# A change to a kernel

A Trainium2 kernel in Tile for eight cores. Each change is traced through the code before it is run; then its result is given, and at the end why.

## The inputs

From the reference program:

~~~python
kernel_name = 'mk_xattn_ffn_d1_seqx_r4_336b1c'
~~~

The reference program's inputs, by name, type and shape, before any split over the cores:

~~~text
x: bfloat16 [8, 256, 256]
ctx_1024: bfloat16 [8, 256, 256]
L0_xattn_W_q: bfloat16 [256, 256]
L0_xattn_W_k: bfloat16 [256, 256]
L0_xattn_W_v: bfloat16 [256, 256]
L0_xattn_b_v: bfloat16 [256]
L0_xattn_W_o: bfloat16 [256, 256]
L0_xattn_b_o: bfloat16 [256]
L0_ffn_wg: bfloat16 [256, 8]
L0_ffn_w1: bfloat16 [8, 256, 1024]
L0_ffn_b1: bfloat16 [8, 1024]
L0_ffn_w2: bfloat16 [8, 1024, 256]
L0_ffn_b2: bfloat16 [8, 256]
~~~

## The kernel

This version passes the check below.

~~~python
import contextlib
import numpy as np
import ml_dtypes
import concourse.bass as bass
from concourse import mybir
BF = mybir.dt.bfloat16
F32 = mybir.dt.float32
ALU = mybir.AluOpType
ACT = mybir.ActivationFunctionType
AX = mybir.AxisListType
R8 = ("core_a", "core_b", "hbm")
NEG = -1.0e30
C_ID, C_N0, C_N1, C_T0, C_T1, C_US, C_ON, C_IO, C_END = 0, 128, 256, 384, 512, 640, 768, 896, 1152
def input_shard_spec():
    return {"x": (R8, None, None), "ctx_1024": (R8, None, None)}
def _tables():
    p = np.arange(128)[:, None]
    f = np.arange(128)[None, :]
    c = np.zeros((128, C_END), np.float32)
    c[:, C_ID:C_ID + 128] = p == f
    strict = np.where(f < p, 0.0, NEG)
    first = strict.copy()
    first[0, 0] = 0.0
    c[:, C_N0:C_N0 + 128] = first
    c[:, C_N1:C_N1 + 128] = strict
    c[:, C_T0:C_T0 + 128] = first.T
    c[:, C_T1:C_T1 + 128] = strict.T
    c[:, C_US:C_US + 128] = p < f
    c[:, C_ON:C_ON + 128] = 1.0
    c[:, C_IO:C_IO + 256] = np.arange(256)[None, :] - 256.0
    rank = np.zeros((8, 128, 16), np.float32)
    for r in range(8):
        rank[r, :, :r] = 1.0
    rank[:, :, 8] = -(p[:, 0] % 32 == 16).astype(np.float32)
    rank[:, :, 9] = 1e-5
    return c.astype(ml_dtypes.bfloat16), rank
def kernel(tc, ins, outs):
    nc = tc.nc
    out = outs[0]
    V, S, G, T = nc.vector, nc.scalar, nc.gpsimd, nc.tensor
    ctab, rtab = _tables()
    ctab = nc.inline_tensor(ctab, "ctab")
    rtab = nc.inline_tensor(rtab, "rtab")
    with contextlib.ExitStack() as es:
        cp = es.enter_context(tc.tile_pool(name="consts", bufs=1))
        wp = es.enter_context(tc.tile_pool(name="weights", bufs=1))
        ap = es.enter_context(tc.tile_pool(name="acts", bufs=1))
        tp = es.enter_context(tc.tile_pool(name="tmp", bufs=2))
        ps = es.enter_context(tc.tile_pool(name="ps", bufs=1, space=bass.MemoryType.PSUM))
        def big(name, shape=(128, 1024), dt=F32):
            return ps.tile(list(shape), dt, tag="w", bufs=3, name=name)
        def one(name, shape=(128, 512), dt=F32):
            return ps.tile(list(shape), dt, tag="q", bufs=2, name=name)
        S.preload_act_table_set("natural_log_exp_and_others")
        zz = cp.tile([128, 512], BF, name="zz")
        wqp = wp.tile([128, 2, 16, 32], BF, name="wqp")
        wkp = wp.tile([128, 2, 16, 32], BF, name="wkp")
        V.memset(zz[:], 0.0)
        G.memset(wkp[:], 0.0)
        V.memset(wqp[:], 0.0)
        warm = big("warm")
        for i in range(8):
            T.matmul(warm[:, 0:512], lhsT=zz[:, 0:128], rhs=zz[:], start=True, stop=True)
        x_sb = ap.tile([128, 2, 256], BF, name="x_sb")
        c_sb = ap.tile([128, 2, 256], BF, name="c_sb")
        ct = cp.tile([128, C_END], BF, name="ct")
        wraw = {n: wp.tile([128, 2, 256], BF, name="w" + n) for n in "qkvo"}
        ld = lambda n: ins["L0_xattn_W_" + n][:, :].rearrange("(k p) f -> p k f", p=128)
        rt = cp.tile([128, 16], F32, name="rt")
        brow = cp.tile([1, 2, 256], BF, name="brow")
        nc.sync.dma_start(out=x_sb[:], in_=ins["x"][0].rearrange("(a p) d -> p a d", p=128))
        nc.scalar.dma_start(out=c_sb[:], in_=ins["ctx_1024"][0].rearrange("(a p) d -> p a d", p=128))
        nc.sync.dma_start(out=ct[:], in_=ctab[:, :])
        nc.scalar.dma_start(out=wraw["k"][:], in_=ld("k"))
        nc.sync.dma_start(out=wraw["q"][:], in_=ld("q"))
        pid = nc.sync.partition_id()
        nc.sync.dma_start(out=rt[:], in_=rtab[bass.ds(pid, 1), :, :].rearrange("o p r -> (o p) r"))
        nc.sync.dma_start(out=wraw["v"][:], in_=ld("v"))
        nc.sync.dma_start(out=brow[:, 0, :], in_=ins["L0_xattn_b_v"][:].unsqueeze(0))
        nc.sync.dma_start(out=brow[:, 1, :], in_=ins["L0_xattn_b_o"][:].unsqueeze(0))
        nc.sync.dma_start(out=wraw["o"][:], in_=ld("o"))
        wg = wp.tile([128, 2, 8], BF, name="wg")
        nc.sync.dma_start(out=wg[:], in_=ins["L0_ffn_wg"][:, :].rearrange("(k p) e -> p k e", p=128))
        b1raw = cp.tile([64, 128], BF, name="b1raw")
        nc.sync.dma_start(out=b1raw[:], in_=ins["L0_ffn_b1"][:, :].rearrange("e (t p) -> (e t) p", p=128))
        b2sb = cp.tile([8, 256], BF, name="b2sb")
        nc.sync.dma_start(out=b2sb[:], in_=ins["L0_ffn_b2"][:, :])
        w1, w2 = [], []
        for e in range(8):
            a = wp.tile([128, 2, 1024], BF, name=f"w1_{e}")
            b = wp.tile([128, 8, 256], BF, name=f"w2_{e}")
            nc.sync.dma_start(out=a[:], in_=ins["L0_ffn_w1"][e].rearrange("(k p) h -> p k h", p=128))
            nc.sync.dma_start(out=b[:], in_=ins["L0_ffn_w2"][e].rearrange("(k p) h -> p k h", p=128))
            w1.append(a)
            w2.append(b)
        ident = ct[:, C_ID:C_ID + 128]
        ones = ct[:, C_ON:C_ON + 128]
        ustrict = ct[:, C_US:C_US + 128]
        krow, eps = rt[:, 8:9], rt[:, 9:10]
        def mask4(c):
            return ct[:, c:c + 128].unsqueeze(1).to_broadcast([128, 4, 128])
        S.copy(out=wkp[:, :, :, 0:16], in_=wraw["k"][:].rearrange("p k (h c) -> p k h c", c=16))
        G.tensor_scalar(out=wqp[:, :, :, 0:16], in0=wraw["q"][:].rearrange("p k (h c) -> p k h c", c=16), scalar1=0.25, scalar2=None, op0=ALU.mult)
        mpad = ap.tile([128, 2, 16, 32], BF, name="mpad")
        G.memset(mpad[:], 0.0)
        va = ap.tile([128, 2, 16, 17], BF, name="va")
        G.memset(va[:, :, :, 16:17], 1.0)
        mskp = ap.tile([128, 2, 2, 8], BF, name="mskp")
        G.memset(mskp[:], 0.0)
        def ln_tile(src, dst, t, nm, eng):
            st = tp.tile([128, 6], F32, name=f"st{nm}{t}", tag="st")
            mv = tp.tile([128, 2], F32, name=f"mv{nm}{t}", tag="mv")
            rs = tp.tile([128, 1], F32, name=f"rs{nm}{t}", tag="rs")
            V.bn_stats(out=st[:], in_=src[:, t, :])
            V.bn_aggr(out=mv[:], in_=st[:])
            S.activation(out=rs[:], in_=mv[:, 1:2], func=ACT.Ln, bias=eps)
            S.activation(out=rs[:], in_=rs[:], func=ACT.Exp, scale=-0.5)
            eng.tensor_scalar(out=dst[:, t, :], in0=src[:, t, :], scalar1=mv[:, 0:1], scalar2=rs[:], op0=ALU.subtract, op1=ALU.mult)
        def transp_t(src, dst, t, eng, nm):
            w = big(f"tp{nm}{t}", (128, 2, 128), BF)
            for k in range(2):
                T.transpose(w[:, k, :], src[:, t, k * 128:(k + 1) * 128], ident)
            eng(dst[:, :, t * 128:(t + 1) * 128], w[:])
        vcopy = lambda o, i: V.tensor_copy(out=o, in_=i)
        scopy = lambda o, i: S.copy(out=o, in_=i)
        cT = ap.tile([128, 2, 256], BF, name="cT")
        xT = ap.tile([128, 2, 256], BF, name="xT")
        xn = ap.tile([128, 2, 256], BF, name="xn")
        for t in range(2):
            transp_t(c_sb, cT, t, scopy, "c")
        for t in range(2):
            ln_tile(x_sb, xn, t, "1", V)
        kps = big("kps")
        kb = ap.tile([128, 4, 256], BF, name="kb")
        for q in range(4):
            for k in range(2):
                T.matmul(kps[:, q * 256:(q + 1) * 256], lhsT=wkp[:, k, 4 * q:4 * q + 4, :].rearrange("p h c -> p (h c)"), rhs=cT[:, k, :], start=(k == 0), stop=(k == 1))
        for hf in range(2):
            S.activation(out=kb[:, 2 * hf:2 * hf + 2, :].rearrange("p q t -> p (q t)"), in_=kps[:, hf * 512:(hf + 1) * 512], func=ACT.Identity, bias=krow)
        for t in range(2):
            transp_t(xn, xT, t, vcopy, "x")
        qps = [one(f"qps{i}", (128, 2, 256)) for i in range(2)]
        qb = ap.tile([128, 4, 256], BF, name="qb")
        for q in range(4):
            for k in range(2):
                T.matmul(qps[q // 2][:, q % 2, :], lhsT=wqp[:, k, 4 * q:4 * q + 4, :].rearrange("p h c -> p (h c)"), rhs=xT[:, k, :], start=(k == 0 and q % 2 == 0), stop=(k == 1), skip_group_check=True)
        for i in range(2):
            V.tensor_copy(out=qb[:, 2 * i:2 * i + 2, :], in_=qps[i][:])
        vps = big("vps")
        for t in range(2):
            o = vps[:, t * 256:(t + 1) * 256]
            T.matmul(o, lhsT=ones[0:1, :], rhs=brow[:, 0, :], start=True, stop=False)
            for k in range(2):
                T.matmul(o, lhsT=cT[:, k, t * 128:(t + 1) * 128], rhs=wraw["v"][:, k, :], start=False, stop=(k == 1))
        S.copy(out=va[:, :, :, 0:16], in_=vps[:, 0:512].rearrange("p (t h c) -> p t h c", t=2, c=16))
        def scores(nm, lhs, rhs, lt, rt_, jp, mask):
            sp = big(nm)
            for q in range(4):
                for j2 in range(2):
                    j = 2 * jp + j2
                    o = j2 * 512 + q * 128
                    T.matmul(sp[:, o:o + 128], lhsT=lhs[32 * j:32 * j + 32, q, lt * 128:(lt + 1) * 128], rhs=rhs[32 * j:32 * j + 32, q, rt_ * 128:(rt_ + 1) * 128], start=(q == 0 or mask is None), stop=(mask is None), skip_group_check=True)
            if mask is not None:
                for j2 in range(2):
                    T.matmul(sp[:, j2 * 512:(j2 + 1) * 512], lhsT=ident, rhs=mask4(mask), start=False, stop=True, skip_group_check=True)
            return sp
        mx4 = mpad[:].rearrange("p t (q j) c -> p t j q c", j=4)
        mtmp = ap.tile([128, 2, 2, 2, 4], F32, name="mtmp")
        qb2 = ap.tile([128, 4, 256], BF, name="qb2")
        pT = ap.tile([128, 3, 16, 128], BF, name="pT")
        def rmax(dst, sp):
            V.tensor_reduce(out=dst, in_=sp[:].rearrange("p (j q i) -> p j q i", j=2, q=4), axis=AX.X, op=ALU.max)
        def addmax(t, jp, eng):
            P = slice(64 * jp, 64 * jp + 64)
            for q in range(4):
                T.matmul(qps[q // 2][P, q % 2, t * 128:(t + 1) * 128], lhsT=mpad[:, t, 4 * q + 2 * jp:4 * q + 2 * jp + 2, :].rearrange("p h c -> p (h c)"), rhs=ident, start=False, stop=True, skip_group_check=True)
            for i in range(2):
                eng(qb2[P, 2 * i:2 * i + 2, t * 128:(t + 1) * 128], qps[i][P, :, t * 128:(t + 1) * 128])
        def expo(sp, blk, jp):
            S.activation(out=pT[:, blk].rearrange("p (q j) i -> p j q i", j=4)[:, 2 * jp:2 * jp + 2], in_=sp[:].rearrange("p (j q i) -> p j q i", j=2, q=4), func=ACT.Exp)
        def smax1(jp):
            for jt in range(2):
                rmax(mtmp[:, jp, jt], scores(f"s1_{jp}{jt}", qb, kb, 1, jt, jp, C_N1 if jt else None))
            V.tensor_tensor(out=mx4[:, 1, 2 * jp:2 * jp + 2, :, 16], in0=mtmp[:, jp, 0], in1=mtmp[:, jp, 1], op=ALU.max)
        def smax0(jp):
            rmax(mx4[:, 0, 2 * jp:2 * jp + 2, :, 16], scores(f"s0_{jp}", qb, kb, 0, 0, jp, C_N0))
        def sexp1(jp):
            expo(scores(f"t1_{jp}", kb, qb2, 0, 1, jp, None), 1, jp)
            expo(scores(f"t2_{jp}", kb, qb2, 1, 1, jp, C_T1), 2, jp)
        def sexp0(jp):
            expo(scores(f"t0_{jp}", kb, qb2, 0, 0, jp, C_T0), 0, jp)
        smax1(0)
        addmax(1, 0, scopy)
        smax1(1)
        sexp1(0)
        addmax(1, 1, scopy)
        smax0(0)
        sexp1(1)
        addmax(0, 0, scopy)
        smax0(1)
        sexp0(0)
        addmax(0, 1, vcopy)
        sexp0(1)
        b1T = cp.tile([128, 64], F32, name="b1T")
        acc = ap.tile([128, 2, 256], F32, name="acc")
        x2 = ap.tile([128, 2, 256], BF, name="x2")
        x2T = ap.tile([128, 2, 256], BF, name="x2T")
        at = ap.tile([128, 2, 256], BF, name="at")
        aT = ap.tile([128, 2, 256], BF, name="aT")
        rden = ap.tile([128, 2, 16], F32, name="rden")
        lg = ap.tile([128, 2, 8], F32, name="lg")
        mx = ap.tile([128, 2, 8], F32, name="mx")
        for t in (1, 0):
            avp = one(f"avp{t}")
            for j in range(4):
                for q in range(4):
                    h = 4 * q + j
                    o = avp[:, h * 17:h * 17 + 17]
                    if t == 0:
                        T.matmul(o, lhsT=pT[:, 0, h, :], rhs=va[:, 0, h, :], start=True, stop=True)
                    else:
                        T.matmul(o, lhsT=pT[:, 1, h, :], rhs=va[:, 0, h, :], start=True, stop=False)
                        T.matmul(o, lhsT=pT[:, 2, h, :], rhs=va[:, 1, h, :], start=False, stop=True)
            av4 = avp[:, 0:272].rearrange("p (h c) -> p h c", c=17)
            V.reciprocal(out=rden[:, t, :], in_=av4[:, :, 16])
            V.tensor_tensor(out=at[:, t].rearrange("p (h c) -> p h c", c=16), in0=av4[:, :, 0:16], in1=rden[:, t, :].unsqueeze(2).to_broadcast([128, 16, 16]), op=ALU.mult)
            transp_t(at, aT, t, scopy, "a")
            op_ = one(f"op{t}", (128, 256))
            T.matmul(op_[:], lhsT=ones[0:1, :], rhs=brow[:, 1, :], start=True, stop=False)
            for k in range(2):
                T.matmul(op_[:], lhsT=aT[:, k, t * 128:(t + 1) * 128], rhs=wraw["o"][:, k, :], start=False, stop=(k == 1))
            V.tensor_tensor(out=acc[:, t], in0=op_[:], in1=x_sb[:, t], op=ALU.add)
            ln_tile(acc, x2, t, "2", V)
            transp_t(x2, x2T, t, vcopy, "y")
            lps = one(f"lps{t}", (128, 8))
            for k in range(2):
                T.matmul(lps[:], lhsT=x2T[:, k, t * 128:(t + 1) * 128], rhs=wg[:, k, :], start=(k == 0), stop=(k == 1))
            V.tensor_copy(out=lg[:, t], in_=lps[:])
            V.max(out=mx[:, t, :], in_=lg[:, t, :])
        bp = big("bp", (128, 64), BF)
        T.transpose(bp[:], b1raw[:], ident[0:64, 0:64])
        S.copy(out=b1T[:], in_=bp[:])
        m12 = ap.tile([128, 2, 8], BF, name="m12")
        msk = ap.tile([128, 2, 2, 8], BF, name="msk")
        V.tensor_tensor(out=m12[:], in0=lg[:], in1=mx[:, :, 1:2].to_broadcast([128, 2, 8]), op=ALU.is_ge)
        cps = big("cps")
        T.matmul(cps[:, 0:16], lhsT=ustrict, rhs=m12[:].rearrange("p t e -> p (t e)"), start=True, stop=False)
        G.tensor_copy(out=mskp[:, 0, 1, :], in_=m12[:, 0, :])
        T.matmul(cps[:, 0:16], lhsT=ones, rhs=mskp[:, 0].rearrange("p t e -> p (t e)"), start=False, stop=True)
        lsel = ap.tile([128, 2, 8], F32, name="lsel")
        V.scalar_tensor_tensor(out=lsel[:], in0=m12[:], scalar=-256.0, in1=cps[:, 0:16].rearrange("p (t e) -> p t e", t=2), op0=ALU.mult, op1=ALU.add)
        pe_ = ap.tile([128, 2, 8, 128], BF, name="pe_")
        for e in range(8):
            for t in range(2):
                V.tensor_scalar(out=pe_[:, t, e, :], in0=ct[:, C_IO:C_IO + 128], scalar1=lsel[:, t, e:e + 1], scalar2=None, op0=ALU.is_equal)
        xd = ap.tile([128, 8, 2, 128], BF, name="xd")
        for eg in range(2):
            dps = big(f"dps{eg}")
            for m in range(2):
                for t in range(2):
                    T.matmul(dps[:, m * 512:(m + 1) * 512], lhsT=x2[:, t, m * 128:(m + 1) * 128], rhs=pe_[:, t, 4 * eg:4 * eg + 4, :].rearrange("p e s -> p (e s)"), start=(t == 0), stop=(t == 1))
            (scopy if eg else vcopy)(xd[:, 4 * eg:4 * eg + 4].rearrange("p e m s -> p m e s"), dps[:].rearrange("p (m e s) -> p m e s", m=2, e=4))
        V.tensor_tensor(out=msk[:, 0], in0=lg[:], in1=mx[:, :, 0:1].to_broadcast([128, 2, 8]), op=ALU.is_ge)
        V.tensor_tensor(out=msk[:, 1], in0=m12[:], in1=msk[:, 0], op=ALU.subtract)
        G.tensor_copy(out=mskp[:, :, 1, :], in_=msk[:, :, 0, :])
        df = ap.tile([128, 2], F32, name="df")
        V.tensor_tensor(out=df[:], in0=mx[:, :, 1], in1=mx[:, :, 0], op=ALU.subtract)
        rr = ap.tile([128, 2, 2], F32, name="rr")
        S.activation(out=rr[:, 1, :], in_=df[:], func=ACT.Exp)
        g1 = ap.tile([128, 2, 2], F32, name="g1")
        V.tensor_scalar(out=rr[:, 0, :], in0=rr[:, 1, :], scalar1=1.0, scalar2=None, op0=ALU.add)
        V.reciprocal(out=g1[:, 0, :], in_=rr[:, 0, :])
        V.tensor_tensor(out=g1[:, 1, :], in0=g1[:, 0, :], in1=rr[:, 1, :], op=ALU.mult)
        cps2 = one("cps2")
        for t in range(2):
            T.matmul(cps2[:, 0:16], lhsT=ones, rhs=msk[:, :, t, :], start=(t == 0), stop=(t == 1))
        cnt = ap.tile([128, 16], F32, name="cnt")
        V.tensor_copy(out=cnt[:], in_=cps2[:, 0:16])
        call = ap.tile([128, 8, 16], F32, name="call")
        with tc.collective(replica_groups=[list(range(8))], shared_outs=[call[:]], sems=1) as cc:
            (recv,) = cc.sems
            inc = cc.remote_dma_broadcast_einops(call[:], cnt[:], remote_sem=recv, repeat="R p f -> S p R f")
            cc.wait_inc(recv, inc, acquire=[call[:]])
        cps3 = one("cps3")
        T.matmul(cps3[:, 0:32], lhsT=ustrict, rhs=msk[:].rearrange("p k t e -> p (k t e)"), start=True, stop=False)
        T.matmul(cps3[:, 0:32], lhsT=ones, rhs=mskp[:].rearrange("p k t e -> p (k t e)"), start=False, stop=True)
        lp = ap.tile([128, 2, 2, 8], F32, name="lp")
        V.tensor_copy(out=lp[:], in_=cps3[:, 0:32].rearrange("p (k t e) -> p k t e", k=2, t=2))
        cw = ap.tile([128, 8, 16], F32, name="cw")
        G.tensor_tensor(out=cw[:], in0=call[:], in1=rt[:, 0:8].unsqueeze(2).to_broadcast([128, 8, 16]), op=ALU.mult)
        base = ap.tile([128, 16], F32, name="base")
        V.tensor_reduce(out=base[:], in_=cw[:].rearrange("p r c -> p c r"), axis=AX.X, op=ALU.add)
        tot = ap.tile([128, 8], F32, name="tot")
        V.tensor_reduce(out=tot[:], in_=call[:, :, 0:8].rearrange("p r c -> p c r"), axis=AX.X, op=ALU.add)
        G.tensor_tensor(out=base[:, 8:16], in0=base[:, 8:16], in1=tot[:], op=ALU.add)
        vld = ap.tile([128, 2, 2, 8], F32, name="vld")
        G.tensor_tensor(out=vld[:], in0=lp[:], in1=base[:].rearrange("p (k e) -> p k e", k=2).unsqueeze(2).to_broadcast([128, 2, 2, 8]), op=ALU.add)
        V.scalar_tensor_tensor(out=vld[:], in0=vld[:], scalar=512.0, in1=msk[:], op0=ALU.is_lt, op1=ALU.mult)
        G.tensor_tensor(out=vld[:], in0=vld[:], in1=g1[:].unsqueeze(3).to_broadcast([128, 2, 2, 8]), op=ALU.mult)
        gate = ap.tile([128, 2, 8], BF, name="gate")
        G.tensor_tensor(out=gate[:], in0=vld[:, 0], in1=vld[:, 1], op=ALU.add)
        ptb = ap.tile([128, 2, 8, 128], BF, name="ptb")
        for t in range(2):
            pps = big(f"pps{t}", (128, 8, 128), BF)
            for e in range(8):
                T.transpose(pps[:, e, :], pe_[:, t, e, :], ident)
            vcopy(ptb[:, t], pps[:])
        gps = big("gps", (128, 512))
        for e in range(8):
            for t in range(2):
                T.matmul(gps[:, e:e + 1], lhsT=pe_[:, t, e, :], rhs=gate[:, t, e:e + 1], start=(t == 0), stop=(t == 1))
        gs = ap.tile([128, 8], F32, name="gs")
        V.tensor_copy(out=gs[:], in_=gps[:, 0:8])
        gtp = big("gtp", (8, 2, 128), BF)
        for t in range(2):
            T.transpose(gtp[:, t, :], gate[:, t, :], ident)
        gT = ap.tile([8, 2, 128], BF, name="gT")
        V.tensor_copy(out=gT[:], in_=gtp[:])
        comb = one("comb", (128, 2, 256))
        for t in range(2):
            T.matmul(comb[:, t, :], lhsT=gT[:, t, :], rhs=b2sb[:], start=(t == 0), stop=False, skip_group_check=True)
        for e in range(8):
            hps = big(f"h{e}")
            hT = tp.tile([128, 8, 128], BF, name=f"hT{e}", tag="hT")
            for ht in range(8):
                for k in range(2):
                    T.matmul(hps[:, ht * 128:(ht + 1) * 128], lhsT=w1[e][:, k, ht * 128:(ht + 1) * 128], rhs=xd[:, e, k, :], start=(k == 0), stop=(k == 1))
            for ht in range(8):
                bias = b1T[:, e * 8 + ht:e * 8 + ht + 1]
                o, i = hT[:, ht, :], hps[:, ht * 128:(ht + 1) * 128]
                if ht < 4:
                    S.activation(out=o, in_=i, func=ACT.Relu, bias=bias)
                else:
                    V.tensor_scalar(out=o, in0=i, scalar1=bias, scalar2=0.0, op0=ALU.add, op1=ALU.max)
            yps = one(f"y{e}", (128, 256))
            for ht in range(8):
                T.matmul(yps[:], lhsT=hT[:, ht, :], rhs=w2[e][:, ht, :], start=(ht == 0), stop=(ht == 7))
            ysb = tp.tile([128, 256], BF, name=f"ysb{e}", tag="ysb")
            S.activation(out=ysb[:], in_=yps[:], func=ACT.Copy, scale=gs[:, e:e + 1])
            for t in range(2):
                T.matmul(comb[:, t, :], lhsT=ptb[:, t, e, :], rhs=ysb[:], start=False, stop=(e == 7), skip_group_check=True)
        fin = ap.tile([128, 2, 256], BF, name="fin")
        every = ap.tile([128, 8, 512], BF, name="every")
        V.tensor_tensor(out=fin[:], in0=comb[:], in1=acc[:], op=ALU.add)
        with tc.collective(replica_groups=[list(range(8))], shared_outs=[every[:]], sems=1) as cc:
            (recv,) = cc.sems
            inc = cc.remote_dma_broadcast_einops(every[:], fin[:].rearrange("p t d -> p (t d)"), remote_sem=recv, repeat="R p f -> S p R f")
            cc.wait_inc(recv, inc, acquire=[every[:]])
        for r in range(8):
            (nc.sync if r % 2 else nc.scalar).dma_start(out=out[r].rearrange("(a p) d -> p a d", p=128), in_=every[:, r].rearrange("p (a d) -> p a d", a=2))
~~~

## The check

Each version is built for the chip and then run in the instruction-level simulator with its race detector on. The run must end, and the outputs must be finite and agree with the reference within bounds. A version can fail by a data race, a semaphore race, a deadlock, NaN or inf, wrong values, a read of memory that it has not written, or a refusal by the build. The simulator fills memory that was never written with NaN and refuses most reads of bytes that still belong to an earlier tile. Tile gives a tile its slot at its first write; tiles of one tag take their slots in the order in which the code first writes them, while other ready work may be reordered; a deadlock over slots is found when the kernel is built. The race detector takes semaphore waits and drains, with what follows from them, as order. Queue order serves between TensorE's matmuls and transposes, except in the row-tile case below; on another engine it does not order a compute instruction's write after an earlier compute instruction's read, whatever the distance. It also counts as data races, when nothing orders them, two engines on one PSUM bank and 32-partition quadrant, reads included; two matmuls from different row tiles of one tiling mode into one bank and quadrant; and two Pool instructions in which different Q7 cores both read or both write the same 16 partitions, the cores being counted from each operand's start partition. A wait on an engine's compute instruction covers its earlier compute instructions. Most reads of SBUF or PSUM bytes last written under another tensor's name are refused, padding included.

## Change 1, to the kernel above

~~~diff
--- before.py
+++ after.py
@@ -5,12 +5,15 @@
 from concourse import mybir
 BF = mybir.dt.bfloat16
 F32 = mybir.dt.float32
+I32 = mybir.dt.int32
+U32 = mybir.dt.uint32
+ET = mybir.EngineType
 ALU = mybir.AluOpType
 ACT = mybir.ActivationFunctionType
 AX = mybir.AxisListType
 R8 = ("core_a", "core_b", "hbm")
 NEG = -1.0e30
-C_ID, C_N0, C_N1, C_T0, C_T1, C_US, C_ON, C_IO, C_END = 0, 128, 256, 384, 512, 640, 768, 896, 1152
+C_ID, C_N0, C_N1, C_T0, C_T1, C_US, C_ON, C_IO, C_E8, C_END = 0, 128, 256, 384, 512, 640, 768, 896, 1408, 1416
 def input_shard_spec():
     return {"x": (R8, None, None), "ctx_1024": (R8, None, None)}
 def _tables():
@@ -27,7 +30,8 @@
     c[:, C_T1:C_T1 + 128] = strict.T
     c[:, C_US:C_US + 128] = p < f
     c[:, C_ON:C_ON + 128] = 1.0
-    c[:, C_IO:C_IO + 256] = np.arange(256)[None, :] - 256.0
+    c[:, C_IO:C_IO + 512] = np.arange(512)[None, :] - 256.0
+    c[:, C_E8:C_E8 + 8] = np.arange(8)[None, :]
     rank = np.zeros((8, 128, 16), np.float32)
     for r in range(8):
         rank[r, :, :r] = 1.0
@@ -46,7 +50,8 @@
         wp = es.enter_context(tc.tile_pool(name="weights", bufs=1))
         ap = es.enter_context(tc.tile_pool(name="acts", bufs=1))
         tp = es.enter_context(tc.tile_pool(name="tmp", bufs=2))
-        ps = es.enter_context(tc.tile_pool(name="ps", bufs=1, space=bass.MemoryType.PSUM))
+        ps1 = contextlib.ExitStack()
+        ps = ps1.enter_context(tc.tile_pool(name="ps", bufs=1, space=bass.MemoryType.PSUM))
         def big(name, shape=(128, 1024), dt=F32):
             return ps.tile(list(shape), dt, tag="w", bufs=3, name=name)
         def one(name, shape=(128, 512), dt=F32):
@@ -210,6 +215,7 @@
         rden = ap.tile([128, 2, 16], F32, name="rden")
         lg = ap.tile([128, 2, 8], F32, name="lg")
         mx = ap.tile([128, 2, 8], F32, name="mx")
+        idx = ap.tile([128, 2, 8], U32, name="idx")
         for t in (1, 0):
             avp = one(f"avp{t}")
             for j in range(4):
@@ -237,32 +243,77 @@
                 T.matmul(lps[:], lhsT=x2T[:, k, t * 128:(t + 1) * 128], rhs=wg[:, k, :], start=(k == 0), stop=(k == 1))
             V.tensor_copy(out=lg[:, t], in_=lps[:])
             V.max(out=mx[:, t, :], in_=lg[:, t, :])
+            V.max_index(out=idx[:, t, :], in_max=mx[:, t, :], in_values=lg[:, t, :])
         bp = big("bp", (128, 64), BF)
         T.transpose(bp[:], b1raw[:], ident[0:64, 0:64])
         S.copy(out=b1T[:], in_=bp[:])
+        b2p = one("b2p", (128, 2, 8), BF)
+        for m in range(2):
+            T.transpose(b2p[:, m, :], b2sb[:, m * 128:(m + 1) * 128], ident[0:8, 0:8])
+        b2T = cp.tile([128, 2, 8], F32, name="b2T")
+        V.tensor_copy(out=b2T[:], in_=b2p[:])
+        ps1.close()
+        ps = es.enter_context(tc.tile_pool(name="ps2", bufs=1, space=bass.MemoryType.PSUM))
+        def bank(name, tag, bufs, shape=(128, 2, 256), dt=F32):
+            return ps.tile(list(shape), dt, tag=tag, bufs=bufs, name=name)
+        e8 = ct[:, C_E8:C_E8 + 8].unsqueeze(1).unsqueeze(1).to_broadcast([128, 2, 2, 8])
+        i4 = idx[:, :, 0:2].rearrange("p t k -> p k t").unsqueeze(3).to_broadcast([128, 2, 2, 8])
+        msk = ap.tile([128, 2, 2, 8], BF, name="msk")
         m12 = ap.tile([128, 2, 8], BF, name="m12")
-        msk = ap.tile([128, 2, 2, 8], BF, name="msk")
-        V.tensor_tensor(out=m12[:], in0=lg[:], in1=mx[:, :, 1:2].to_broadcast([128, 2, 8]), op=ALU.is_ge)
-        cps = big("cps")
-        T.matmul(cps[:, 0:16], lhsT=ustrict, rhs=m12[:].rearrange("p t e -> p (t e)"), start=True, stop=False)
+        cum = ap.tile([128, 2, 2, 8], BF, name="cum")
+        idf = ap.tile([128, 2, 2], F32, name="idf")
+        V.tensor_copy(out=idf[:], in_=idx[:, :, 0:2].rearrange("p t k -> p k t"))
+        i4 = idf[:].unsqueeze(3).to_broadcast([128, 2, 2, 8])
+        V.tensor_tensor(out=msk[:], in0=e8, in1=i4, op=ALU.is_equal)
+        V.tensor_tensor(out=m12[:], in0=msk[:, 0], in1=msk[:, 1], op=ALU.add)
         G.tensor_copy(out=mskp[:, 0, 1, :], in_=m12[:, 0, :])
-        T.matmul(cps[:, 0:16], lhsT=ones, rhs=mskp[:, 0].rearrange("p t e -> p (t e)"), start=False, stop=True)
+        V.tensor_tensor(out=cum[:], in0=e8, in1=i4, op=ALU.is_gt)
+        G.tensor_copy(out=mskp[:, 1, 1, :], in_=msk[:, 1, 0, :])
+        mskq = ap.tile([128, 2, 8], BF, name="mskq")
+        G.memset(mskq[:, 0, :], 0.0)
+        G.tensor_copy(out=mskq[:, 1, :], in_=msk[:, 0, 0, :])
+        ra = bank("ra", "y", 2, (128, 512))
+        cb = bank("cb", "y", 2, (128, 512))
+        for t in range(2):
+            T.matmul(cb[:, 0:8], lhsT=ones, rhs=m12[:, t, :], start=(t == 0), stop=(t == 1))
+        T.matmul(ra[:, 0:16], lhsT=ustrict, rhs=m12[:].rearrange("p t e -> p (t e)"), start=True, stop=False)
+        T.matmul(ra[:, 0:16], lhsT=ones, rhs=mskp[:, 0].rearrange("p t e -> p (t e)"), start=False, stop=True)
+        ni = ap.tile([1, 16], I32, name="ni")
+        V.tensor_scalar(out=ni[:, 0:8], in0=cb[0:1, 0:8], scalar1=1.0, scalar2=None, op0=ALU.max)
         lsel = ap.tile([128, 2, 8], F32, name="lsel")
-        V.scalar_tensor_tensor(out=lsel[:], in0=m12[:], scalar=-256.0, in1=cps[:, 0:16].rearrange("p (t e) -> p t e", t=2), op0=ALU.mult, op1=ALU.add)
-        pe_ = ap.tile([128, 2, 8, 128], BF, name="pe_")
-        for e in range(8):
+        V.scalar_tensor_tensor(out=lsel[:], in0=m12[:], scalar=-256.0, in1=ra[:, 0:16].rearrange("p (t e) -> p t e", t=2), op0=ALU.mult, op1=ALU.add)
+        why = "counts and prefix sums of the 512 local assignments"
+        for eng, et in ((T, ET.PE), (V, ET.DVE), (S, ET.Activation)):
+            _, nv = nc.values_load_multi_w_load_instructions(ni[0:1, 0:8], [et], min_val=1, max_val=256, skip_runtime_bounds_check_because=why)
+            for g in range(2):
+                eng.move_shape([eng.shape_register(4 * g + i) for i in range(4)], [[(1, nv[4 * g + i])] for i in range(4)])
+            if et != ET.PE:
+                for g in range(2):
+                    eng.move_shape([eng.shape_register(8 + 4 * g + i) for i in range(4)], [[(1, nv[4 * g + i]), (256, 2)] for i in range(4)])
+        for k in range(2):
             for t in range(2):
-                V.tensor_scalar(out=pe_[:, t, e, :], in0=ct[:, C_IO:C_IO + 128], scalar1=lsel[:, t, e:e + 1], scalar2=None, op0=ALU.is_equal)
-        xd = ap.tile([128, 8, 2, 128], BF, name="xd")
-        for eg in range(2):
-            dps = big(f"dps{eg}")
-            for m in range(2):
-                for t in range(2):
-                    T.matmul(dps[:, m * 512:(m + 1) * 512], lhsT=x2[:, t, m * 128:(m + 1) * 128], rhs=pe_[:, t, 4 * eg:4 * eg + 4, :].rearrange("p e s -> p (e s)"), start=(t == 0), stop=(t == 1))
-            (scopy if eg else vcopy)(xd[:, 4 * eg:4 * eg + 4].rearrange("p e m s -> p m e s"), dps[:].rearrange("p (m e s) -> p m e s", m=2, e=4))
-        V.tensor_tensor(out=msk[:, 0], in0=lg[:], in1=mx[:, :, 0:1].to_broadcast([128, 2, 8]), op=ALU.is_ge)
-        V.tensor_tensor(out=msk[:, 1], in0=m12[:], in1=msk[:, 0], op=ALU.subtract)
-        G.tensor_copy(out=mskp[:, :, 1, :], in_=msk[:, :, 0, :])
+                T.matmul(cb[:, 8:16], lhsT=ones, rhs=cum[:, k, t, :], start=(k == 0 and t == 0), stop=(k == 1 and t == 1))
+        for t in range(2):
+            T.matmul(cb[:, 16:32], lhsT=ones, rhs=msk[:, :, t, :], start=(t == 0), stop=(t == 1))
+        T.matmul(ra[:, 16:32], lhsT=ustrict, rhs=msk[:, 0].rearrange("p t e -> p (t e)"), start=True, stop=False)
+        T.matmul(ra[:, 16:32], lhsT=ones, rhs=mskq[:].rearrange("p t e -> p (t e)"), start=False, stop=True)
+        T.matmul(ra[:, 32:48], lhsT=ustrict, rhs=msk[:, 1].rearrange("p t e -> p (t e)"), start=True, stop=False)
+        T.matmul(ra[:, 32:48], lhsT=ones, rhs=mskp[:, 1].rearrange("p t e -> p (t e)"), start=False, stop=True)
+        offc = ap.tile([128, 24], F32, name="offc")
+        V.tensor_copy(out=offc[:], in_=cb[:, 8:32])
+        V.tensor_copy(out=ni[:, 8:16], in_=cb[0:1, 8:16])
+        offv = {}
+        for eng, et in ((V, ET.DVE), (S, ET.Activation)):
+            _, offv[et] = nc.values_load_multi_w_load_instructions(ni[0:1, 8:16], [et], min_val=0, max_val=512, skip_runtime_bounds_check_because=why)
+        cnt = ap.tile([128, 16], F32, name="cnt")
+        G.tensor_copy(out=cnt[:], in_=offc[:, 8:24])
+        call = ap.tile([128, 8, 16], F32, name="call")
+        with tc.collective(replica_groups=[list(range(8))], shared_outs=[call[:]], sems=1) as cc:
+            (recv,) = cc.sems
+            inc = cc.remote_dma_broadcast_einops(call[:], cnt[:], remote_sem=recv, repeat="R p f -> S p R f")
+            cc.wait_inc(recv, inc, acquire=[call[:]])
+        lp = ap.tile([128, 2, 2, 8], F32, name="lp")
+        V.tensor_copy(out=lp[:], in_=ra[:, 16:48].rearrange("p (k t e) -> p k t e", k=2, t=2))
         df = ap.tile([128, 2], F32, name="df")
         V.tensor_tensor(out=df[:], in0=mx[:, :, 1], in1=mx[:, :, 0], op=ALU.subtract)
         rr = ap.tile([128, 2, 2], F32, name="rr")
@@ -271,74 +322,101 @@
         V.tensor_scalar(out=rr[:, 0, :], in0=rr[:, 1, :], scalar1=1.0, scalar2=None, op0=ALU.add)
         V.reciprocal(out=g1[:, 0, :], in_=rr[:, 0, :])
         V.tensor_tensor(out=g1[:, 1, :], in0=g1[:, 0, :], in1=rr[:, 1, :], op=ALU.mult)
-        cps2 = one("cps2")
-        for t in range(2):
-            T.matmul(cps2[:, 0:16], lhsT=ones, rhs=msk[:, :, t, :], start=(t == 0), stop=(t == 1))
-        cnt = ap.tile([128, 16], F32, name="cnt")
-        V.tensor_copy(out=cnt[:], in_=cps2[:, 0:16])
-        call = ap.tile([128, 8, 16], F32, name="call")
-        with tc.collective(replica_groups=[list(range(8))], shared_outs=[call[:]], sems=1) as cc:
-            (recv,) = cc.sems
-            inc = cc.remote_dma_broadcast_einops(call[:], cnt[:], remote_sem=recv, repeat="R p f -> S p R f")
-            cc.wait_inc(recv, inc, acquire=[call[:]])
-        cps3 = one("cps3")
-        T.matmul(cps3[:, 0:32], lhsT=ustrict, rhs=msk[:].rearrange("p k t e -> p (k t e)"), start=True, stop=False)
-        T.matmul(cps3[:, 0:32], lhsT=ones, rhs=mskp[:].rearrange("p k t e -> p (k t e)"), start=False, stop=True)
-        lp = ap.tile([128, 2, 2, 8], F32, name="lp")
-        V.tensor_copy(out=lp[:], in_=cps3[:, 0:32].rearrange("p (k t e) -> p k t e", k=2, t=2))
+        prod = ap.tile([128, 2, 2, 2, 8], F32, name="prod")
+        ro = ap.tile([128, 2, 8], F32, name="ro")
+        G.tensor_tensor(out=ro[:], in0=lsel[:], in1=offc[:, 0:8].unsqueeze(1).to_broadcast([128, 2, 8]), op=ALU.add)
+        G.tensor_tensor(out=prod[:, 0], in0=msk[:], in1=ro[:].unsqueeze(1).to_broadcast([128, 2, 2, 8]), op=ALU.mult)
+        slot = ap.tile([128, 2, 2, 2], F32, name="slot")
+        V.tensor_reduce(out=slot[:, 0], in_=prod[:, 0], axis=AX.X, op=ALU.add)
         cw = ap.tile([128, 8, 16], F32, name="cw")
         G.tensor_tensor(out=cw[:], in0=call[:], in1=rt[:, 0:8].unsqueeze(2).to_broadcast([128, 8, 16]), op=ALU.mult)
-        base = ap.tile([128, 16], F32, name="base")
-        V.tensor_reduce(out=base[:], in_=cw[:].rearrange("p r c -> p c r"), axis=AX.X, op=ALU.add)
-        tot = ap.tile([128, 8], F32, name="tot")
-        V.tensor_reduce(out=tot[:], in_=call[:, :, 0:8].rearrange("p r c -> p c r"), axis=AX.X, op=ALU.add)
-        G.tensor_tensor(out=base[:, 8:16], in0=base[:, 8:16], in1=tot[:], op=ALU.add)
-        vld = ap.tile([128, 2, 2, 8], F32, name="vld")
-        G.tensor_tensor(out=vld[:], in0=lp[:], in1=base[:].rearrange("p (k e) -> p k e", k=2).unsqueeze(2).to_broadcast([128, 2, 2, 8]), op=ALU.add)
-        V.scalar_tensor_tensor(out=vld[:], in0=vld[:], scalar=512.0, in1=msk[:], op0=ALU.is_lt, op1=ALU.mult)
-        G.tensor_tensor(out=vld[:], in0=vld[:], in1=g1[:].unsqueeze(3).to_broadcast([128, 2, 2, 8]), op=ALU.mult)
-        gate = ap.tile([128, 2, 8], BF, name="gate")
-        G.tensor_tensor(out=gate[:], in0=vld[:, 0], in1=vld[:, 1], op=ALU.add)
-        ptb = ap.tile([128, 2, 8, 128], BF, name="ptb")
-        for t in range(2):
-            pps = big(f"pps{t}", (128, 8, 128), BF)
+        G.tensor_tensor(out=cw[:, :, 8:16], in0=cw[:, :, 8:16], in1=call[:, :, 0:8], op=ALU.add)
+        for w in (4, 2, 1):
+            G.tensor_tensor(out=cw[:, 0:w], in0=cw[:, 0:w], in1=cw[:, w:2 * w], op=ALU.add)
+        G.tensor_tensor(out=prod[:, 1], in0=lp[:], in1=cw[:, 0].rearrange("p (k e) -> p k e", k=2).unsqueeze(2).to_broadcast([128, 2, 2, 8]), op=ALU.add)
+        G.tensor_tensor(out=prod[:, 1], in0=prod[:, 1], in1=msk[:], op=ALU.mult)
+        for w in (4, 2, 1):
+            G.tensor_tensor(out=prod[:, 1, :, :, 0:w], in0=prod[:, 1, :, :, 0:w], in1=prod[:, 1, :, :, w:2 * w], op=ALU.add)
+        gk = ap.tile([128, 2, 2], F32, name="gk")
+        G.tensor_scalar(out=gk[:], in0=prod[:, 1, :, :, 0], scalar1=512.0, scalar2=None, op0=ALU.is_lt)
+        G.tensor_tensor(out=gk[:], in0=gk[:], in1=g1[:], op=ALU.mult)
+        gm = ap.tile([128, 2, 2, 512], BF, name="gm")
+        for t in range(2):
+            for k in range(2):
+                G.tensor_scalar(out=gm[:, t, k, :], in0=ct[:, C_IO:C_IO + 512], scalar1=slot[:, 0, k, t:t + 1], scalar2=gk[:, k, t:t + 1], op0=ALU.is_equal, op1=ALU.mult)
+        pe_ = ap.tile([128, 2, 8, 256], BF, name="pe_")
+        xd = ap.tile([128, 8, 2, 256], BF, name="xd")
+        yT = ap.tile([128, 2, 768], BF, name="yT")
+        hT = ap.tile([128, 2, 8, 256], BF, name="hT")
+        r1 = lambda eng, a, e: a.shape_from_register(eng.shape_register(e))
+        r2 = lambda eng, a, e: a.shape_from_register(eng.shape_register(8 + e))
+        def onehot(e):
+            for t in range(2):
+                V.tensor_scalar(out=pe_[:, t, e, :], in0=ct[:, C_IO:C_IO + 256], scalar1=lsel[:, t, e:e + 1], scalar2=None, op0=ALU.is_equal)
+        def dispatch(e):
+            d = bank(f"d{e}", "d", 2)
+            for m in range(2):
+                for t in range(2):
+                    T.matmul(r1(T, d[:, m], e), lhsT=x2[:, t, m * 128:(m + 1) * 128], rhs=r1(T, pe_[:, t, e], e), start=(t == 0), stop=(t == 1), skip_group_check=True)
+            if e % 2:
+                S.activation(out=r2(S, xd[:, e], e), in_=r2(S, d[:], e), func=ACT.Copy)
+            else:
+                V.tensor_copy(out=r2(V, xd[:, e], e), in_=r2(V, d[:], e))
+        def layer1(e):
+            for hp in range(4):
+                h = bank(f"h{e}_{hp}", "h", 4)
+                for j in range(2):
+                    ht = 2 * hp + j
+                    for k in range(2):
+                        T.matmul(r1(T, h[:, j], e), lhsT=w1[e][:, k, ht * 128:(ht + 1) * 128], rhs=r1(T, xd[:, e, k], e), start=(k == 0), stop=(k == 1), skip_group_check=True)
+                for j in range(2):
+                    ht = 2 * hp + j
+                    bias = b1T[:, e * 8 + ht:e * 8 + ht + 1]
+                    if j:
+                        S.activation(out=r1(S, hT[:, e % 2, ht], e), in_=r1(S, h[:, j], e), func=ACT.Relu, bias=bias)
+                    else:
+                        V.tensor_scalar(out=r1(V, hT[:, e % 2, ht], e), in0=r1(V, h[:, j], e), scalar1=bias, scalar2=0.0, op0=ALU.add, op1=ALU.max)
+        def layer2(e):
+            y = bank(f"y{e}", "y", 2)
+            for m in range(2):
+                for ht in range(8):
+                    T.matmul(r1(T, y[:, m], e), lhsT=w2[e][:, ht, m * 128:(m + 1) * 128], rhs=r1(T, hT[:, e % 2, ht], e), start=(ht == 0), stop=(ht == 7), skip_group_check=True)
+            S.activation(out=yT[:, 0, bass.ds(offv[ET.Activation][e], 256)], in_=y[:, 0], func=ACT.Identity, bias=b2T[:, 0, e:e + 1])
+            V.tensor_scalar(out=yT[:, 1, bass.ds(offv[ET.DVE][e], 256)], in0=y[:, 1], scalar1=b2T[:, 1, e:e + 1], scalar2=None, op0=ALU.add)
+        gT = ap.tile([128, 4, 256], BF, name="gT")
+        def ffn():
+            for e in range(3):
+                onehot(e)
+            dispatch(0)
+            dispatch(1)
+            layer1(0)
             for e in range(8):
-                T.transpose(pps[:, e, :], pe_[:, t, e, :], ident)
-            vcopy(ptb[:, t], pps[:])
-        gps = big("gps", (128, 512))
-        for e in range(8):
+                if e + 3 < 8:
+                    onehot(e + 3)
+                if e + 2 < 8:
+                    dispatch(e + 2)
+                if e + 1 < 8:
+                    layer1(e + 1)
+                layer2(e)
+        with tc.manual_schedule(engines={ET.PE, ET.DVE, ET.Activation}):
+            ffn()
+        for t in range(2):
+            V.tensor_tensor(out=gm[:, t, 0], in0=gm[:, t, 0], in1=gm[:, t, 1], op=ALU.add)
+        gp = bank("gp", "d", 2, (128, 4, 256), BF)
+        for t in range(2):
+            for st in range(4):
+                T.transpose(gp[:, st, t * 128:(t + 1) * 128], gm[:, t, 0, st * 128:(st + 1) * 128], ident)
+        V.tensor_copy(out=gT[:], in_=gp[:])
+        comb = bank("comb", "y", 2)
+        ysl = ap.tile([128, 4, 256], BF, name="ysl")
+        for st in range(4):
+            yp = bank(f"yp{st}", "h", 4, (128, 256), BF)
+            for m in range(2):
+                T.transpose(yp[:, m * 128:(m + 1) * 128], yT[:, m, st * 128:(st + 1) * 128], ident)
+            (scopy if st % 2 else vcopy)(ysl[:, st], yp[:])
+        for st in range(4):
             for t in range(2):
-                T.matmul(gps[:, e:e + 1], lhsT=pe_[:, t, e, :], rhs=gate[:, t, e:e + 1], start=(t == 0), stop=(t == 1))
-        gs = ap.tile([128, 8], F32, name="gs")
-        V.tensor_copy(out=gs[:], in_=gps[:, 0:8])
-        gtp = big("gtp", (8, 2, 128), BF)
-        for t in range(2):
-            T.transpose(gtp[:, t, :], gate[:, t, :], ident)
-        gT = ap.tile([8, 2, 128], BF, name="gT")
-        V.tensor_copy(out=gT[:], in_=gtp[:])
-        comb = one("comb", (128, 2, 256))
-        for t in range(2):
-            T.matmul(comb[:, t, :], lhsT=gT[:, t, :], rhs=b2sb[:], start=(t == 0), stop=False, skip_group_check=True)
-        for e in range(8):
-            hps = big(f"h{e}")
-            hT = tp.tile([128, 8, 128], BF, name=f"hT{e}", tag="hT")
-            for ht in range(8):
-                for k in range(2):
-                    T.matmul(hps[:, ht * 128:(ht + 1) * 128], lhsT=w1[e][:, k, ht * 128:(ht + 1) * 128], rhs=xd[:, e, k, :], start=(k == 0), stop=(k == 1))
-            for ht in range(8):
-                bias = b1T[:, e * 8 + ht:e * 8 + ht + 1]
-                o, i = hT[:, ht, :], hps[:, ht * 128:(ht + 1) * 128]
-                if ht < 4:
-                    S.activation(out=o, in_=i, func=ACT.Relu, bias=bias)
-                else:
-                    V.tensor_scalar(out=o, in0=i, scalar1=bias, scalar2=0.0, op0=ALU.add, op1=ALU.max)
-            yps = one(f"y{e}", (128, 256))
-            for ht in range(8):
-                T.matmul(yps[:], lhsT=hT[:, ht, :], rhs=w2[e][:, ht, :], start=(ht == 0), stop=(ht == 7))
-            ysb = tp.tile([128, 256], BF, name=f"ysb{e}", tag="ysb")
-            S.activation(out=ysb[:], in_=yps[:], func=ACT.Copy, scale=gs[:, e:e + 1])
-            for t in range(2):
-                T.matmul(comb[:, t, :], lhsT=ptb[:, t, e, :], rhs=ysb[:], start=False, stop=(e == 7), skip_group_check=True)
+                T.matmul(comb[:, t, :], lhsT=gT[:, st, t * 128:(t + 1) * 128], rhs=ysl[:, st], start=(st == 0 and t == 0), stop=(st == 3), skip_group_check=True)
         fin = ap.tile([128, 2, 256], BF, name="fin")
         every = ap.tile([128, 8, 512], BF, name="every")
         V.tensor_tensor(out=fin[:], in0=comb[:], in1=acc[:], op=ALU.add)
~~~

### Trace

Step 1. Hunks in order.
- Names and table: I32, U32, ET added; `C_IO` widens to 512 columns, `C_E8` holds 0..7, `C_END` becomes 1416.
- Pools: the first PSUM pool moves to its own stack `ps1`, closed after `b2p`. A second pool `ps2` has tags "y" (2), "d" (2), "h" (4).
- Routing: `idx` from `V.max_index`; `msk` and `cum` built by comparing `e8` with `idf`, `m12` by adding `msk[:, 0]` and `msk[:, 1]`; `mskq` added.
- Counts: `ra`, `cb` in tag "y"; `ni` is an int32 row loaded into registers on PE, DVE and Activation; shape registers 0..7 and 8..15 are set.
- Collective: `cnt` now comes from `offc` on Pool; `cps2` and `cps3` go.
- Gates: `ro`, `prod`, `slot`, `cw`, `gk`, `gm` mostly on Pool.
- FFN: register-shaped matmuls and copies on `pe_`, `xd`, `hT`; `y` is evacuated into `yT` at a register offset; then `gp`, `gT`, `yp`, `ysl`, `comb`.

Step 2. Table. `C_IO` = 896 plus 512 is 1408, and `C_E8` plus 8 is 1416 = `C_END`. Values -256..255 are exact in bf16. Closed.

Step 3. PSUM space. `big` takes 4 KiB times 3 and `one` 2 KiB times 2, so 16 KiB; the pool closes before `ps2` writes. `ps2` takes 2+2+4 = 8 banks of 2 KiB, and `gp` as [128,4,256] bf16 is 2 KiB. Both fit exactly. These banks carry bytes written earlier under `ps1` names.

Step 4. Are the routing numbers right? `cum` is 1 where e > idx, so `cb[:, 8:16]` counts assignments to experts below e: the start offset. `cb[:, 0:8]` is the count n_e from `m12`. `lsel` is rank-256 for a selected token and at least 0 otherwise, so columns -256..-1 match only selected ones. `slot` is rank+off-256, at most 255, inside the 512-wide iota. The removed `cps3` prefix is rebuilt in `ra[:, 16:48]` with `mskq` and `mskp[:, 1]`. `cw[:, :, 8:16] += call[:, :, 0:8]` and the 4,2,1 fold give the old `base`. These close by arithmetic.

Step 5. Do accumulation groups in `ra` and `cb` clear each other? Each `start=True` follows the previous group's `stop` in TensorE order: in `cb` 0:8, then 8:16, then 16:32. The skill's PSUM page says a first matmul clears bits over the bank and not data, so finished columns keep their sums. Closed.

Step 6. Operand legality. `G.tensor_copy(out=cnt[:], in_=offc[:, 8:24])` reads SBUF, not PSUM. The other Pool inputs (`lsel`, `offc`, `call`, `lp`, `ct` among them) are also SBUF. Transposes into `b2p`, `gp`, `yp` write bf16 from bf16 with even unit-step runs. The register-load and shape-register builders are not printed, so their limits stay open. `mskq[:, 0, :]` is zeroed and `mskq[:, 1, :]` copied before the `ra[:, 16:32]` matmul.

Step 7. Slots in the manual order. "d": d0, d1, then d2 after d0's copy. "h": four banks for expert 0, reused by expert 1 after their reads. "y": ra, cb, y0 and so on. y0 needs `ra` finished; `lp`, its last reader, stands before the block. y1 needs `cb` finished, whose last reads are `offc` and `ni`. `gp`, `yp` and `comb` come after the loop. No cycle appears from the printed order.

Step 8. Two engines read one `h` bank: V takes `h[:, 0]`, S takes `h[:, 1]`. Could that race? The passing code had the same shape of access, but the closing fact is that Tile serializes same-bank pairs from two engines within a tensor. The same applies to `y[:, 0]` on S and `y[:, 1]` on V.

Step 9. Register-shaped reads against writes. With n_e = 64 as an example (512 assignments over 8 experts average 64):
- `d`: the matmul writes `r1(T, d[:, m], e)`, columns 0..63 for m = 0 and 1. The read `r2(V, d[:], e)` is [(1, 64), (256, 2)], the same columns.
- `xd`: written with that shape, read by `r1(T, xd[:, e, k], e)`, 64 columns.
- `h`: 64 columns written, 64 read by `r1(S, h[:, j], e)` or `r1(V, h[:, j], e)`.
- `hT`: 64 written, 64 read in `layer2`.
All four agree.

Step 10. Now `y`. Its only writes are `T.matmul(r1(T, y[:, m], e), ...)`, n_e columns in each 256-column half. The reads are `S.activation(out=yT[:, 0, bass.ds(offv[ET.Activation][e], 256)], in_=y[:, 0], ...)` and its V partner on `y[:, 1]`. These carry no `shape_from_register`: all 256 columns are read. For e = 0 with n_0 = 64, columns 64..255 of y0 were not written by y0. Does any memset cover them? No line writes `y` otherwise. y0 takes a "y" slot whose earlier contents are `ra` (columns 0..47) and below it a `ps1` tile. So those columns hold another tensor's data, or none. Only n_e = 256 for an expert would make the read clean, and the counts sum to 512, so at most two of eight experts can have it.

Step 11. Is the surplus harmless in value? Expert e+1's window starts at off_e + n_e and overwrites the surplus in order on each engine; after the last expert the surplus lies past column 512, within 768 (512 + 256). So `yT[:, :, 0:512]` would end right, and the final sums would be right. That is a deliberate overwrite, but the check judges the read itself: most reads of bytes last written under another name are refused, padding included. Later trips fare no better: y2 in y0's bank reads columns beyond n_2 that belong to y0 or older tiles.

Step 12. The tail. `gT`, `ysl` and `comb` are fully written before they are read; `comb` starts once at st = 0, t = 0, so t = 1 finds its bits clear and overwrites. No further fault.

Step 13. Weighing. The one fault found is certain for nearly any routing: the first evacuation of `y0` reads 256 columns where n_0 were written. No race or cycle seen in the printed lines precedes it. The unseen register builders leave some chance of a build refusal. The forecast is a refused read of stale PSUM bytes at `layer2(0)`.

Verdict before the run: it reads memory that it has not written, or goes out of bounds (chance of passing: 8 in 100).

### Result

The version read memory that it had not written, or went out of bounds.

~~~text
concourse.bass_interp.WorkerFailure: Worker process crashed during simulation: 4 (exit code 1), 5 (exit code 1), 7 (exit code 1), 8 (exit code 1)
Worker 4 raised RuntimeError: Attempt to read data for psum tensor y0_854 (id: 47) accessed memory that's potentially conflicting with
- t0_0_395 (line 56, id: 20)
- tpy1_487 (line 56, id: 25)
~~~

## Trying a fix

Step 10 found this: worker 4's refused tensor `y0_854` is the first `y`, read over 256 columns per half where `r1` limits the writes. `t0_0_395` and `tpy1_487`, both from line 56, name older `big` tiles whose bytes lie under the unwritten columns.

~~~diff
--- before.py
+++ after.py
@@ -379,7 +379,8 @@
         def layer2(e):
             y = bank(f"y{e}", "y", 2)
+            T.matmul(y[:].rearrange("p m s -> p (m s)"), lhsT=zz[:, 0:128], rhs=zz[:], start=True, stop=False, skip_group_check=True)
             for m in range(2):
                 for ht in range(8):
-                    T.matmul(r1(T, y[:, m], e), lhsT=w2[e][:, ht, m * 128:(m + 1) * 128], rhs=r1(T, hT[:, e % 2, ht], e), start=(ht == 0), stop=(ht == 7), skip_group_check=True)
+                    T.matmul(r1(T, y[:, m], e), lhsT=w2[e][:, ht, m * 128:(m + 1) * 128], rhs=r1(T, hT[:, e % 2, ht], e), start=False, stop=(ht == 7), skip_group_check=True)
             S.activation(out=yT[:, 0, bass.ds(offv[ET.Activation][e], 256)], in_=y[:, 0], func=ACT.Identity, bias=b2T[:, 0, e:e + 1])
             V.tensor_scalar(out=yT[:, 1, bass.ds(offv[ET.DVE][e], 256)], in0=y[:, 1], scalar1=b2T[:, 1, e:e + 1], scalar2=None, op0=ALU.add)
~~~

The zero product writes all 512 fp32 columns of `y`, exactly one bank, and sets their bits, so the narrower products add onto zero and both 256-column reads are covered. Surplus columns in `yT` become the bias, and later windows overwrite those below 512. No memory is added, since `zz` stays allocated. The remaining risk is a fault hidden in the windowed writes or in the tail. Chance of passing: 80 in 100.

The patched version passed the check.

The pass confirms that the refused read is gone and that no later fault shows; the patched version was not run on a chip. The patch cures the fault: each `y` now holds its own zeros in the surplus columns. It gives up a little of the narrowing, one full-bank product per expert. Shaping both evacuations with `r1` would keep the width, but no run tested that.

## Why change 1 failed

The deciding rule is the check's own: most reads of SBUF or PSUM bytes last written under another tensor's name are refused. Before the change each `yps` product wrote all 256 columns that its evacuation read.

By the code only the checker objects. Each surplus column of `yT` below 512 is overwritten by a later expert's copy into the same half, and the transposes read only columns 0..511.

The trace in hindsight. The cause was right, and step 10 decided it. Step 8 is false in "The passing code had the same shape of access": there `if ht < 4` gave ScalarE the first 512 fp32 columns of `hps`, one bank, and VectorE the second bank, so the two engines never shared one. The trace closed that step on Tile's same-bank ordering anyway. Steps 7 and 10 guessed that y0 follows `ra`; the first matmul printed writes `cb`, and the message shows neither. Step 6 left the register builders open; the pass of the patched version shows that the build accepts them.

To carry over. When matmul outputs are given a register-held width, compare the written extent of each PSUM tile with every read of it; a read left at full width takes in bytes of earlier tiles unless something else, such as the zero product here, has written the rest of the tile. The check refuses it even if the surplus that it copies is later overwritten.
